# A change to a kernel

A Trainium2 kernel in raw Bass. Each change is traced through the code before it is run; then its result is given, and at the end why.

## The inputs

From the reference program:

~~~python
kernel_name = 'mk_seq_preln_d2_jaxref_r8_4b84d8'
~~~

The reference program's inputs, by name, type and shape:

~~~text
L0_attn_in_features: float32 [16, 256, 128]
L0_attn_Wq: float32 [128, 128]
L0_attn_Wk: float32 [128, 128]
L0_attn_Wv: float32 [128, 128]
L0_attn_Wo: float32 [128, 128]
L0_ffn_router_w: float32 [128, 8]
L0_ffn_router_b: float32 [8]
L0_ffn_w1: float32 [8, 128, 512]
L0_ffn_b1: float32 [8, 512]
L0_ffn_w2: float32 [8, 512, 128]
L0_ffn_b2: float32 [8, 128]
L1_attn_wq: float32 [64, 128]
L1_attn_wk: float32 [64, 128]
L1_attn_wv: float32 [64, 128]
L1_attn_wo: float32 [128, 64]
L1_ffn_w_gate: float32 [128, 8]
L1_ffn_b_gate: float32 [8]
L1_ffn_W1: float32 [8, 128, 512]
L1_ffn_b1: float32 [8, 512]
L1_ffn_W2: float32 [8, 512, 128]
L1_ffn_b2: float32 [8, 128]
~~~

## The kernel

This version passes the check below. Parts that the changes do not touch are left out, as marked.

~~~python
import concourse.bass as bass
from concourse import mybir
from concourse.alu_op_type import AluOpType as ALU
from contextlib import ExitStack
F32 = mybir.dt.float32
BF16 = mybir.dt.bfloat16
I32 = mybir.dt.int32
ACT = mybir.ActivationFunctionType
AX = mybir.AxisListType
P = 128
NSEQ, S, D = 16, 256, 128
TPS = S // P
NT = NSEQ * TPS
H, DH = 16, 8
NQ = H // 4
EPS = 1e-5
NPART = 3
# ... lines 18 to 20 left out
KS = NPART * NPART * DH
KM = KS + NPART
MASKED = -1e30
def counts(value):
    return not isinstance(value, int) or value > 0
def value(eng, v):
    return v if isinstance(v, int) else eng.to_reg(v)
def load_pack(nc, sp, t, dram, w):
    sp.dma_start(t[f"wpack{w}"][:, :, 0:PK], dram[f"wpack{w}"]).then_inc(t["packs_loaded"], 16)
    sp.dma_start(t[f"wpack{w}"][:, :, PK:PK + D], dram[f"b2r{w}"].unsqueeze(0).to_broadcast([P, E, D])).then_inc(t["packs_loaded"], 16)
# ... lines 31 to 34 left out
        stats, mean, rstd, tmp = t["stats"][:, start:NT, :], t["mean"][:, start:NT], t["rstd"][:, start:NT], t["ntmp"][:, :, start:NT]
# ... lines 36 to 60 left out
def causal_attention(nc, t, dram, scratch):
    NU = 12
    NB = 4
    LEAD = 3
    EARLY = LEAD * TPS
    WR, LD = 1, NPART + NPART * NPART
    x, mean, rstd = t["x"], t["mean"], t["rstd"]
    with ExitStack() as ctx:
        def sb(name, shape, dt):
            return ctx.enter_context(nc.sbuf_tensor(name, shape, dt))
        def sem(name):
            return ctx.enter_context(nc.semaphore(name))
        xn = sb("xn", [P, TPS, D], F32)
        xnT = [sb(f"xnT{i}", [D, S], F32) for i in range(NB)]
# ... lines 75 to 80 stand in the diff
        mparts = mpad[:, :, 0:NPART * H].rearrange("p s (a h) -> p s a h", h=H)
        mT = sb("mT", [NPART * H, S], BF16)
        pT = [sb(f"pT{u}", [P, 3 * 512], F32) for u in range(NQ)]
        oT = [sb(f"oT{i}", [P, NQ // 2, S], F32) for i in range(2)]
        rcp = sb("rcp", [P, TPS, H], F32)
        on = sb("on", [P, TPS, D], F32)
        turn = sb("turn", [P, NQ], F32)
        onT = sb("onT", [D, S], F32)
# ... lines 89 to 92 left out
        qst, kst, vaug = t["qst"], t["kst"], t["vaug"]
# ... lines 94 to 98 left out
        xn_ready, xnT_done, xnT_ready = sem("xn_ready"), sem("xnT_done"), sem("xnT_ready")
        qk_done, part1_ready, resid_ready = sem("qk_done"), sem("part1_ready"), sem("resid_ready")
        part2_ready, parts_ready = sem("part2_ready"), sem("parts_ready")
        parts_stored = [sem(f"parts_stored{i}") for i in range(2)]
        stack_loaded = [sem(f"stack_loaded{i}") for i in range(NB)]
        def transfers(c, r, n, k):
            return (c + (n - r)) * (k * 16 // n)
        unit_done, unit_reduced = sem("unit_done"), sem("unit_reduced")
        msplit, mparts_ready = sem("msplit"), sem("mparts_ready")
        mT_done, mT_ready, mrows_loaded = sem("mT_done"), sem("mT_ready"), sem("mrows_loaded")
        v_done, v_ready = sem("v_done"), sem("v_ready")
        scores_done, probs_ready, probs_causal, av_done, oT_ready = sem("scores_done"), sem("probs_ready"), sem("probs_causal"), sem("av_done"), sem("oT_ready")
        o_done, rcp_ready, on_ready = sem("o_done"), sem("rcp_ready"), sem("on_ready")
        onT_done, onT_ready, out_done, x_added = sem("onT_done"), sem("onT_ready"), sem("out_done"), sem("x_added")
# ... lines 113 to 118 stand in the diff
        r_xrT_done, r_xrT_ready, r_both_ready = sem("r_xrT_done"), sem("r_xrT_ready"), sem("r_both_ready")
        r_lg_done, r_lg_read, r_picked, r_ranked = sem("r_lg_done"), sem("r_lg_read"), sem("r_picked"), sem("r_ranked")
        r_rank_read, r_seated, scattered = sem("r_rank_read"), sem("r_seated"), t["scattered"]
# ... lines 122 to 126 left out
        def bank_of(c):
            return 1 - c % 2 if isinstance(c, int) and c < LEAD else 1
        def v_bank(c):
            return 0 if isinstance(c, int) and c == 0 else 1
# ... lines 131 to 136 stand in the diff
                body(b, b % NB, s1=b + LEAD < NSEQ, s2=b + 1 < NSEQ, s4=b > 0)
            tail(NSEQ - 1, (NSEQ - 1) % NB)
        @block.tensor
        def _(pe):
            def transpose_x(c, r, normed):
                pe.wait_ge(xn_ready, c + 1)
                if counts(normed):
                    pe.wait_ge(on_ready, normed * 2)
                if isinstance(c, int) and c == 0:
                    pe.wait_ge(ident_ready, 2)
                before = c - 1 if isinstance(c, int) and c < LEAD else c
                if counts(before):
# ... lines 149 to 152 left out
            def turn_rows(b, g, h, pair):
                first, n = half(g, h)
                i = first + 2 * pair
                if 2 * pair >= n:
                    return
                bank = 1 - pair
                pe.wait_ge(r_xr_ready, i + 2)
                pe.wait_ge(on_ready, 2 * b)
                if bank == 1:
                    pe.wait_ge(resid_ready, min(b + LEAD, NSEQ))
                for k in range(2):
                    last = nc.tensor.transpose(mix_ps[:, bank, S + k * P:S + (k + 1) * P], rxr[:, i + k, 0, 0:D], ident[:])
                last.then_inc(r_xrT_done, 1)
# ... lines 166 to 168 left out
            def logits(b, g, h):
                first, n = half(g, h)
                pe.wait_ge(r_xrT_ready, turned(b))
                pe.wait_ge(consts_loaded, 16 * 10)
                for k in range(n):
                    last = nc.tensor.matmul(mix_ps[:, 0, k * E:(k + 1) * E], rxrT[h][:, k * P:(k + 1) * P], t["wr0"][:],
                                            start=True, stop=True)
                last.then_inc(r_lg_done, 1)
            def rank(g):
# ... lines 178 to 180 left out
                nc.tensor.matmul(out.rearrange("p j e -> p (j e)"), t["before"][:], rpick[:, 0:J + 1, :].rearrange("p j e -> p (j e)"),
                                 start=True, stop=False, skip_group_check=True)
# ... lines 183 to 187 left out
            def project_qk(c, r):
# ... lines 189 to 195 left out
                nc.tensor.matmul(mix_ps[:, bank_of(c), S:2 * S], t["wk0"][:], xnT[r][:], start=True, stop=True).then_inc(qk_done, 1)
# ... lines 197 to 209 left out
            def unit(c, r, k):
                if k == 0:
                    pe.wait_ge(stack_loaded[r], transfers(c, r, NB, LD))
                if k == 1 and counts(c):
                    pe.wait_ge(mT_ready, c)
                if counts(c * NU + k - 1):
# ... lines 216 to 221 left out
                for j in range(n):
                    last = nc.tensor.matmul(bank[:, j, :], qst[r][0:KS, h0 + j, s * P:(s + 1) * P],
                                            kst[r][0:KS, h0 + j, 0:keys], start=False, stop=True, skip_group_check=True)
# ... lines 225 to 229 left out
                    last = nc.tensor.transpose(out[:, s * P:(s + 1) * P], mpad[:, s, :], identb[:])
                last.then_inc(mT_done, 1)
            def scores(c, r, u):
# ... lines 233 to 238 stand in the diff
                    keys = slice(0, P) if bk < 2 else slice(P, S)
                    if bk < 2:
                        for n in range(2):
                            h = head_of(u, 2 * bk + n)
                            last = nc.tensor.matmul(sc_ps[:, bk, n * S:(n + 1) * S], kst[r][0:KM, h, keys],
                                                    qst[r][0:KM, h, :], start=True, stop=True)
                    else:
                        for n in range(4):
                            last = nc.tensor.matmul(sc_ps[:, 2, n * P:(n + 1) * P], kst[r][0:KM, head_of(u, n), keys],
                                                    qst[r][0:KM, head_of(u, n), P:S], start=True, stop=True)
                last.then_inc(scores_done, 1)
            def values(c, r, u):
                if u == 0:
                    pe.wait_ge(v_ready, 2 * (c + 1))
                pe.wait_ge(probs_causal, c * NQ + u + 1)
                if u == 0 and counts(c):
                    pe.wait_ge(oT_ready, c)
                col = (u // 2) * S
                for j in range(4):
                    nc.tensor.matmul(av_ps[32 * j:32 * j + 32, col:col + S], vaug[r % 2][:, 0, head_of(u, j), :], pT[u][:, j * S:(j + 1) * S],
# ... lines 259 to 288 left out
            def prologue():
# ... lines 290 to 296 left out
                pe.wait_ge(mask_ready, 1)
# ... lines 298 to 360 left out
        def _(act):
            def copy_xT(c, r):
                act.wait_ge(xnT_done, c + 1)
                if counts(c - NB + 1):
                    act.wait_ge(v_done, c - NB + 1)
                if counts(c - NB + 1):
                    act.wait_ge(qk_done, c - NB + 1)
                nc.scalar.copy(xnT[r][:], mix_ps[:, bank_of(c), 0:S]).then_inc(xnT_ready, 1)
            def first_part(c, r):
                act.wait_ge(qk_done, c + 1)
                if counts(c - 1):
                    act.wait_ge(parts_stored[r % 2], transfers(c - 2, r % 2, 2, WR))
                nc.scalar.copy(parts[r % 2][:, :, 0, :], mix_ps[:, bank_of(c), :].rearrange("p (w s) -> p w s", w=2)).then_inc(part1_ready, 1)
            def copy_mT(c, r):
                act.wait_ge(mT_done, c + 1)
                if counts(c * 16):
                    act.wait_ge(mrows_loaded, c * 16)
                nc.scalar.copy(mT[:], max_ps[:, 0, :].bitcast(BF16)[0:NPART * H, 0:S]).then_inc(mT_ready, 1)
            def exp(c, u):
                act.wait_ge(scores_done, c * NQ + u + 1)
                if counts((c - 1) * NQ + u + 1):
                    act.wait_ge(av_done, (c - 1) * NQ + u + 1)
                nc.scalar.activation(pT[u][:], sc_ps[:].rearrange("p a s -> p (a s)"), ACT.Exp,
                                     scale=float(DH) ** -0.5).then_inc(probs_ready, 1)
            def take_oT(c, r):
                act.wait_ge(av_done, NQ * (c + 1))
                nc.scalar.copy(oT[r % 2][:].rearrange("p u s -> p (u s)"), av_ps[:]).then_inc(oT_ready, 1)
            def copy_onT(c):
# ... lines 389 to 391 left out
                nc.scalar.copy(onT[:], mix_ps[:, 0, 0:S]).then_inc(onT_ready, 1)
# ... lines 393 to 397 left out
            def take_rows(g, h, pair):
                first, n = half(g, h)
                i = first + 2 * pair
                if 2 * pair >= n:
                    return
                act.wait_ge(r_xrT_done, i // 2 + 1)
                if 2 * g + h >= 2:
                    act.wait_ge(r_lg_done, 2 * g + h - 1)
                nc.scalar.copy(rxrT[h][:, 2 * pair * P:(2 * pair + 2) * P], mix_ps[:, 1 - pair, S:2 * S]).then_inc(r_xrT_ready, 1)
# ... lines 407 to 410 left out
            def take_v(c, r):
                act.wait_ge(v_done, c + 1)
                if counts(NQ * (c - 1)):
                    act.wait_ge(av_done, NQ * (c - 1))
                pairs = vaug[r % 2][:].rearrange("p s (g i) w -> p (s g) i w", i=2)
                for i in range(2):
                    nc.scalar.copy(pairs[:, :, i, (DH + 1) * i:(DH + 1) * i + DH],
                                   mix_ps[:, v_bank(c), 0:S].rearrange("p (g i d) -> p g i d", i=2, d=DH)[:, :, i, :]).then_inc(v_ready, 1)
            def standard_deviations(n, tiles):
                act.wait_ge(var_ready, n)
                nc.scalar.activation(ntmp[:, 4, tiles], ntmp[:, 3, tiles], ACT.Sqrt, bias=t["eps"][:]).then_inc(std_ready, 1)
# ... lines 422 to 433 stand in the diff
                standard_deviations(2, slice(EARLY, NT))
                copy_mT(0, 0)
            def body(b, r, s1=True, s2=True, s4=True):
                g, at = stage(b)
                if s4:
                    take_oT(b - 1, (r - 1) % NB)
# ... lines 440 to 446 left out
                if s1:
                    copy_xT(b + LEAD, (r + LEAD) % NB)
                if at == "B":
                    take_rows(g, 0, 0)
                if at == "C":
                    take_rows(g, 1, 0)
# ... lines 453 to 471 left out
        def _(dve):
# ... lines 473 to 477 left out
            def scales(n, first, end):
# ... lines 479 to 494 left out
            def normalise(c):
                if counts(c):
                    dve.wait_ge(xnT_done, c)
                for s in range(TPS):
                    i = c * TPS + s
                    last = nc.vector.tensor_scalar(xn[:, s, :], x[:, bass.ds(i, 1), :].rearrange("p a d -> p (a d)"),
                                                   mean[:, bass.ds(i, 1)], rstd[:, bass.ds(i, 1)], ALU.subtract, ALU.mult)
                last.then_inc(xn_ready, 1)
            def residual(c, r):
                dve.wait_ge(part1_ready, c + 1)
                if counts(c):
                    dve.wait_ge(parts_ready, c)
# ... lines 507 to 532 left out
            def normalise_o(c):
# ... lines 534 to 537 left out
                nc.vector.reciprocal(rcp[:].rearrange("p s (g i) -> p s g i", i=2), o[:, :, :, :, DH]).then_inc(rcp_ready, 1)
# ... lines 539 to 545 left out
            def add_x(c):
                dve.wait_ge(out_done, c + 1)
                xs = x[:, bass.ds(c * TPS, TPS), :].rearrange("p s d -> p (s d)")
                nc.vector.tensor_tensor(xs, mix_ps[:, 0, S:2 * S], xs, ALU.add).then_inc(x_added, 1)
# ... lines 550 to 554 left out
            def link(ins):
                done[0] += 1
                ins.then_inc(r_step, 1)
                dve.wait_ge(r_step, done[0])
# ... lines 559 to 583 left out
            def take_logits(g, h):
                first, n = half(g, h)
                dve.wait_ge(r_lg_done, 2 * g + h + 1)
                nc.vector.tensor_tensor(rlg[:, 4 * h:4 * h + n, :], mix_ps[:, 0, 0:n * E].rearrange("p (t e) -> p t e", e=E),
                                        t["br0"][:].unsqueeze(1).to_broadcast([P, n, E]), ALU.add).then_inc(r_lg_read, 1)
                dve.wait_ge(r_lg_read, 2 * g + h + 1)
# ... lines 590 to 621 left out
            def seat(g):
                first, n = ROUTED[g]
                J = 2 * n
                link(nc.vector.tensor_tensor(rplace[:, 0:J, :], rplace[:, 0:J, :], rpick[:, 0:J, :], ALU.mult))
                link(nc.vector.reduce_sum(rposf[:, 0:J], rplace[:, 0:J, :], axis=AX.X))
                nc.vector.tensor_copy(rseats[:, :, first:first + n], rposf[:, 0:J].rearrange("p (k t) -> p k t", k=2)).then_inc(r_seated, 1)
                dve.wait_ge(r_seated, g + 1)
            def prologue():
# ... lines 630 to 634 left out
                for va in vaug:
                    for i in range(2):
                        nc.vector.memset(va[:].rearrange("p s (g i) w -> p (s g) i w", i=2)[:, :, i, (DH + 1) * i + DH:(DH + 1) * i + DH + 1], 1.0).then_inc(vaug_ready, 1)
# ... lines 638 to 652 left out
                nc.vector.tensor_copy(t["before"][:], t["tri"][:, 0:P])
# ... lines 654 to 718 left out
        def _(pool):
            def other_parts(c, r):
                pool.wait_ge(part2_ready, c + 1)
                nc.gpsimd.tensor_tensor(parts[r % 2][:, :, 2, :], resid[:], parts[r % 2][:, :, 1, :],
                                        ALU.subtract).then_inc(parts_ready, 1)
            def drop_future(c, u):
                pool.wait_ge(probs_ready, c * NQ + u + 1)
                nc.gpsimd.tensor_tensor(turn[:, u:u + 1], t["eps"][:], t["eps"][:], ALU.add)
                square = pT[u][:, 0:4 * S].rearrange("p (h q) -> p h q", q=S)[:, :, 0:P]
                nc.gpsimd.affine_select(out=square, in_=square, compare_op=ALU.is_ge, fill=0.0, base=0,
                                        pattern=[[0, 4], [1, P]], channel_multiplier=-1)
                square = pT[u][:, 4 * S:4 * S + 4 * P].rearrange("p (h q) -> p h q", q=P)
                nc.gpsimd.affine_select(out=square, in_=square, compare_op=ALU.is_ge, fill=0.0, base=0,
                                        pattern=[[0, 4], [1, P]], channel_multiplier=-1).then_inc(probs_causal, 1)
            def scatter(g, lo, hi):
                first, n = ROUTED[g]
                for m in range(lo, min(hi, 2 * n)):
                    k, i = m // n, first + m % n
                    pool.wait_ge(r_seated, g + 1)
                    pool.wait_ge(r_xr_ready, first + n)
                    if k == 1:
# ... lines 740 to 745 stand in the diff
                pool.wait_ge(blank, 3)
                for name in ("ident", "identb"):
                    nc.gpsimd.affine_select(out=t[name][:], in_=t[name][:], compare_op=ALU.not_equal, fill=1.0,
# ... lines 749 to 767 stand in the diff
                drop_future(b, 1)
                if at == "C" and g:
                    scatter(g - 1, 10, 11)
                drop_future(b, 2)
                if s1:
                    other_parts(b + LEAD, (r + LEAD) % NB)
# ... lines 774 to 784 left out
        def _(sp):
            def store_parts(c, r):
                p = r % 2
                ready, readers = value(sp, c + 1), value(sp, transfers(c - 2, (r - 2) % NB, NB, LD))
                sp.wait_ge(parts_ready, ready)
                if counts(readers):
                    sp.wait_ge(stack_loaded[(r - 2) % NB], readers)
                sp.dma_start(scratch[p].rearrange("w a d h s -> (d h) (w a) s"), parts[p][:].rearrange("p w a s -> p (w a) s")
                             ).then_inc(parts_stored[p], 16)
            def load_rows(c, r):
                ready = value(sp, c + 1)
# ... lines 796 to 818 stand in the diff
                for name in ("wq0", "wk0"):
                    sp.dma_start(t[name][:], dram[name]).then_inc(wqk_loaded, 16)
                sp.dma_start(x[:, EARLY:NT, :], xv[:, EARLY:NT, :]).then_inc(x_rest, 16)
                for name in ("wv0", "wo0"):
                    sp.dma_start(t[name][:], dram[name]).then_inc(wvo_loaded, 16)
                for name in ("wr0", "wr1", "wq1", "wkv1", "wo1", "cst", "tri", "ids"):
                    sp.dma_start(t[name][:], dram[name]).then_inc(consts_loaded, 16)
                for name in ("br0", "br1"):
# ... lines 827 to 835 stand in the diff
                if s1:
                    store_parts(b + LEAD, (r + LEAD) % NB)
                if s2:
                    load_rows(b + 1, (r + 1) % NB)
                if s1:
                    load_stack(b + LEAD, (r + LEAD) % NB, b + 2)
# ... lines 842 to 844 left out
CAP = NT * P
RT = P
NTHR = CAP // RT
REGION = CAP + RT
PK = 2 * FF + FC
NOWHERE = 1 << 20
def n_tiles(slots):
    return 2 * (((slots * NT * P - E) // RT + E + 1) // 2)
# ... lines 853 to 856 left out
    tcmp, tl, ends, past, here, ef, first, row, left, padf = b
# ... lines 858 to 879 left out
    link(nc.vector.scalar_tensor_tensor(out=row[:], in0=ef[:], scalar=float(REGION), in1=row[:], op0=ALU.mult, op1=ALU.add))
# ... lines 881 to 895 left out
def route(nc, t, slots, w, dram, start, GT, NG):
    J = slots * GT
    cuts = (0, (GT + 1) // 2, GT)
    x, mean, rstd, cst = t["x"], t["mean"], t["rstd"], t["cst"]
    rev, region = cst[:, 0:E], cst[:, E + NTHR + n_tiles(2):2 * E + NTHR + n_tiles(2)]
    gates = t["gates"]
    with ExitStack() as ctx:
        def sb(name, shape, dt):
            return ctx.enter_context(nc.sbuf_tensor(f"{name}_{w}", shape, dt))
        def ps(name, shape):
            return ctx.enter_context(nc.psum_tensor(f"{name}_{w}", shape, F32))
        def sem(name):
            return ctx.enter_context(nc.semaphore(name))
# ... lines 909 to 921 left out
        scattered, counted = t["scattered"], sem("counted")
        xr_ready, both_ready, xT_done, xT_ready = sem("xr_ready"), sem("both_ready"), sem("xT_done"), sem("xT_ready")
        lg_done, lg_read, picked, ranked, rank_read = sem("lg_done"), sem("lg_read"), sem("picked"), sem("ranked"), sem("rank_read")
        seated, gate_in, gate_exp, step = sem("seated"), sem("gate_in"), sem("gate_exp"), sem("step")
# ... lines 926 to 934 left out
        def _(dve):
            done = [0]
            def link(ins):
                done[0] += 1
                ins.then_inc(step, 1)
                dve.wait_ge(step, done[0])
            def normalise(g):
                par = g
                for k in range(GT):
                    i = start + g * GT + k
                    nc.vector.tensor_scalar(xr[par][:, k, 0, 0:D], x[:, i, :], mean[:, i:i + 1], rstd[:, i:i + 1],
                                            ALU.subtract, ALU.mult).then_inc(xr_ready, 1)
# ... lines 947 to 952 left out
            def choose(g):
# ... lines 954 to 967 left out
            def seat(g):
                ts = slice(start + g * GT, start + (g + 1) * GT)
                dve.wait_ge(ranked, g + 1)
                link(nc.vector.tensor_tensor(place[:], rank_ps[:, 0:J, :], filled[:].unsqueeze(1).to_broadcast([P, J, E]), ALU.add))
                link(nc.vector.tensor_tensor(place[:], place[:], pick[:, 0:J, :], ALU.mult))
                nc.vector.tensor_tensor(filled[:], rank_ps[:, J, :], filled[:], ALU.add).then_inc(rank_read, 1)
                link(nc.vector.reduce_sum(posf[:], place[:], axis=AX.X))
                nc.vector.tensor_copy(seats[:, :, ts], posf[:].rearrange("p (k t) -> p k t", k=slots)).then_inc(seated, 1)
                dve.wait_ge(seated, g + 1)
                dve.wait_ge(rank_read, g + 1)
# ... lines 978 to 1001 left out
        def _(act):
            for g in range(NG):
                for h in range(2):
                    n, rows = 2 * g + h, (cuts[h + 1] - cuts[h]) * P
# ... lines 1006 to 1008 left out
                    nc.scalar.copy(xrT[h][:, 0:rows], xT_ps[h][:, 0:rows]).then_inc(xT_ready, 1)
# ... lines 1010 to 1018 left out
        def _(pe):
            def logits(g):
# ... lines 1021 to 1036 left out
            def rank(g):
# ... lines 1038 to 1041 left out
                nc.tensor.matmul(rank_ps[:].rearrange("p j e -> p (j e)"), t["before"][:], pick[:].rearrange("p j e -> p (j e)"),
                                 start=True, stop=False, skip_group_check=True)
# ... lines 1044 to 1067 left out
def experts(nc, t, slots, w, ys):
    NI, pads, tidx, queue = n_tiles(slots) // 2, t["pads"], t["tidx"], t["queue"]
    ident, wpack = t["ident"], t[f"wpack{w}"]
    with ExitStack() as ctx:
        def sb(name, shape, n=2, dt=F32):
            return [ctx.enter_context(nc.sbuf_tensor(f"{name}{i}_{w}", shape, dt)) for i in range(n)]
        def ps(name, shape):
            return ctx.enter_context(nc.psum_tensor(f"{name}_{w}", shape, F32))
        def sem(name):
            return ctx.enter_context(nc.semaphore(name))
# ... lines 1078 to 1083 left out
        xt_loaded = [sem(f"xt_loaded{i}") for i in range(4)]
        y_stored = t[f"y_stored{w}"]
        xT_done, xT_ready, w_ready = sem("xT_done"), sem("xT_ready"), sem("w_ready")
        go_ready = sem("go_ready")
        h_done, hT_ready, y_done, y_ready = sem("h_done"), sem("hT_ready"), sem("y_done"), sem("y_ready")
# ... lines 1089 to 1118 left out
        def _(sp):
            def load(i, r):
                rows = [sp.value_load(tidx[0:1, 1, bass.ds(i * 2 + s, 1)], min_val=0, max_val=E * REGION - RT) for s in range(2)]
# ... lines 1122 to 1125 left out
                for s in range(2):
                    sp.dma_start(xt[r][:, s, :], queue[bass.ds(rows[s], RT), :]).then_inc(xt_loaded[r], 16)
            sp.wait_ge(t["scattered"], 16 * NT * (2 + w))
# ... lines 1129 to 1238 left out
def combine(nc, t, ys, out):
    x, gates = t["x"], t["gates"]
    NCH = 8
# ... lines 1242 to 1244 left out
    with ExitStack() as ctx:
        back = ctx.enter_context(nc.sbuf_tensor("last_back", [P, NT, D], F32))
        loaded = t["loaded"]
        added, stored = ctx.enter_context(nc.semaphore("last_added")), ctx.enter_context(nc.semaphore("stored"))
        block = ctx.enter_context(nc.Block())
        @block.sync
        def _(sp):
            wait_results(sp, t, 1, 1)
            for c in range(NCH):
                sp.dma_start(back[:, c * CT:(c + 1) * CT, :], ys_v[0, c]).then_inc(loaded[c], 16)
            for c in range(NCH):
                sp.wait_ge(added, (c + 1) * CT)
                sp.dma_start(out_v[c], x[:, c * CT:(c + 1) * CT, :]).then_inc(stored, 16)
            sp.wait_ge(stored, 16 * NCH)
        @block.vector
        def _(dve):
            for i in range(NT):
                if i % CT == 0:
                    dve.wait_ge(loaded[i // CT], 48)
# ... lines 1264 to 1275 stand in the diff
    ys_v = ys.rearrange("(k c t p) d -> k c p t d", k=2, c=NCH, p=P)
    o = E + NTHR + n_tiles(2)
    region = cst[:, o:o + E]
    with ExitStack() as ctx:
        def sb(name, shape, dt=F32):
            return ctx.enter_context(nc.sbuf_tensor(f"{name}_1", shape, dt))
        def ps(name):
            return ctx.enter_context(nc.psum_tensor(f"{name}_1", [P, 512], F32))
        def sem(name):
            return ctx.enter_context(nc.semaphore(f"{name}_1"))
        back = sb("back", [P, 2, NT, D])
        AT, B = sb("AT", [D, D]), sb("B", [D, D])
        xn = [sb(f"xn{i}", [P, TPS, D]) for i in range(2)]
        xnT = [sb(f"xnT{i}", [D, S]) for i in range(2)]
        g_sb, t1, m_sb = [sb(f"g{i}", [D, D]) for i in range(2)], [sb(f"t1{i}", [D, D]) for i in range(2)], [sb(f"m{i}", [D, D]) for i in range(2)]
        shift = sb("shift", [P, NT])
        xrT = [sb(f"xrT{i}", [D, 512]) for i in range(2)]
        lg, gexp, gsum = sb("lg", [P, NT, E]), sb("gexp", [P, NT, E]), sb("gsum", [P, NT])
# ... lines 1294 to 1297 left out
        weighed, added, combined, step = sem("weighed"), sem("added"), sem("combined"), sem("step")
        var_ready, std_ready, shift_ready = sem("var_ready"), sem("std_ready"), sem("shift_ready")
        ab_done, ab_ready = sem("ab_done"), sem("ab_ready")
        xn_ready, g_done, xg_ready, t1_done, t1_ready = sem("xn_ready"), sem("g_done"), sem("xg_ready"), sem("t1_done"), sem("t1_ready")
        m_done, m_ready, o_done, x_added = sem("m_done"), sem("m_ready"), sem("o_done"), sem("x_added")
        xr_ready, xrT_done, xrT_ready, lg_done, lg_read = sem("xr_ready"), sem("xrT_done"), sem("xrT_ready"), sem("lg_done"), sem("lg_read")
        picked, ranked, seated = sem("picked"), sem("ranked"), sem("seated")
        counted, gate_in, gate_exp = sem("counted"), sem("gate_in"), sem("gate_exp")
        block = ctx.enter_context(nc.Block())
# ... lines 1307 to 1318 stand in the diff
        @block.sync
        def _(sp):
            wait_results(sp, t, 2, 0)
            for c in range(NCH):
# ... lines 1323 to 1327 left out
        def _(pool):
# ... lines 1329 to 1332 left out
            def scatter(j):
                g = [n for n, (first, k) in enumerate(LATER) if first <= j < first + k][0]
                pool.wait_ge(seated, g + 1)
                pool.wait_ge(xr_ready, j + 1)
                scatter_rows(nc, t, scattered, 0, j)
            for c in range(AHEAD):
                add(c)
            sent = 0
# ... lines 1341 to 1347 stand in the diff
                scatter(j)
        @block.scalar
        def _(act):
            def weigh(c):
                for j in range(TPS * c, TPS * c + TPS):
                    if j % CT == 0:
                        act.wait_ge(loaded[j // CT], 32)
                    nc.scalar.mul(back[:, 0, j, :], back[:, 0, j, :], gates[:, 0, j:j + 1]).then_inc(weighed, 1)
            def deviations(n, first, k):
                act.wait_ge(var_ready, n + 1)
                nc.scalar.activation(ntmp[:, 4, first:first + k], ntmp[:, 3, first:first + k], ACT.Sqrt, bias=t["eps"][:]).then_inc(std_ready, 1)
            def take_xg(i):
                act.wait_ge(g_done, i + 1)
                if i >= 2:
                    act.wait_ge(o_done, i - 1)
                nc.scalar.copy(xnT[i % 2][:], x_ps[:, 0:S])
                nc.scalar.copy(g_sb[i % 2][:], g_ps[:, 0:D]).then_inc(xg_ready, 1)
            def take_m(i):
                act.wait_ge(m_done, i + 1)
                if i >= 2:
                    act.wait_ge(o_done, i - 1)
                nc.scalar.copy(m_sb[i % 2][:], m_ps[:, 0:D]).then_inc(m_ready, 1)
# ... lines 1370 to 1374 left out
            def route_rows(h):
                g, first, n = halves[h]
# ... lines 1377 to 1379 left out
            def take_rows(h):
                g, first, n = halves[h]
                act.wait_ge(xrT_done, h + 1)
                if h >= 2:
                    act.wait_ge(lg_done, h - 1)
                nc.scalar.copy(xrT[h % 2][:, 0:n * P], xr_ps[:, 0:n * P]).then_inc(xrT_ready, 1)
            act.wait_ge(ab_done, 1)
            nc.scalar.copy(AT[:], t1_ps[:, 0:D])
            nc.scalar.mul(B[:], m_ps[:, 0:D], (3.0 / DL) ** 0.5).then_inc(ab_ready, 1)
# ... lines 1389 to 1411 stand in the diff
                    route_rows(h)
            act.wait_ge(gate_in, 1)
            nc.scalar.activation(gexp[:], gexp[:], ACT.Exp).then_inc(gate_exp, 1)
        @block.tensor
        def _(pe):
# ... lines 1417 to 1443 left out
            def turn_rows(h):
                g, first, n = halves[h]
                pe.wait_ge(xr_ready, first + n)
                if h:
                    pe.wait_ge(xrT_ready, h)
                for k in range(n):
                    last = nc.tensor.transpose(xr_ps[:, k * P:(k + 1) * P], rxr[:, first + k, 0, 0:D], ident[:])
                last.then_inc(xrT_done, 1)
            def logits(h):
                g, first, n = halves[h]
                pe.wait_ge(xrT_ready, h + 1)
                if h:
                    pe.wait_ge(lg_read, h)
                for k in range(n):
                    last = nc.tensor.matmul(lg_ps[:, k * E:(k + 1) * E], xrT[h % 2][:, k * P:(k + 1) * P], t["wr1"][:], start=True, stop=True)
                last.then_inc(lg_done, 1)
            def rank(g):
                J = LATER[g][1]
                pe.wait_ge(picked, g + 1)
                out = rank_ps[:, 0:(J + 1) * E].rearrange("p (j e) -> p j e", e=E)
                nc.tensor.matmul(out.rearrange("p j e -> p (j e)"), t["before"][:], pick[:, 0:J + 1, :].rearrange("p j e -> p (j e)"),
                                 start=True, stop=False, skip_group_check=True)
                for j in range(J):
                    last = nc.tensor.matmul(out[:, j + 1:J + 1, :], t["onesb"][:], pick[:, j:j + 1, :].to_broadcast([P, J - j, E]),
                                            start=False, stop=(j == J - 1), skip_group_check=True)
                last.then_inc(ranked, 1)
            nc.tensor.matmul(t1_ps[:, 0:D], t["wkv1"][:, 0:D], t["wq1"][:], start=True, stop=True)
            nc.tensor.matmul(m_ps[:, 0:D], t["wkv1"][:, D:2 * D], t["wo1"][:], start=True, stop=True).then_inc(ab_done, 1)
# ... lines 1472 to 1489 stand in the diff
            def link(ins):
                done[0] += 1
                ins.then_inc(step, 1)
                dve.wait_ge(step, done[0])
            def over_e(a):
                return a.unsqueeze(2).to_broadcast([P, a.shape[1], E])
            def combine_rows(c):
                for j in range(TPS * c, TPS * c + TPS):
                    dve.wait_ge(added, j + 1)
                    nc.vector.scalar_tensor_tensor(out=x[:, j, :], in0=back[:, 1, j, :], scalar=gates[:, 1, j:j + 1],
                                                   in1=x[:, j, :], op0=ALU.mult, op1=ALU.add).then_inc(combined, 1)
                for j in range(TPS * c, TPS * c + TPS):
                    dve.wait_ge(combined, j + 1)
                    last = nc.vector.bn_stats(stats[:, j, :], x[:, j, :])
                return last
            def scales(first, n):
                ts = slice(first, first + n)
# ... lines 1507 to 1515 left out
            def inverse(n, first, k):
                dve.wait_ge(std_ready, n + 1)
                link(nc.vector.reciprocal(rstd[:, first:first + k], ntmp[:, 4, first:first + k]))
            def normalise(i):
                if i >= 2:
                    dve.wait_ge(g_done, i - 1)
                for s in range(TPS):
                    j = i * TPS + s
                    last = nc.vector.tensor_scalar(xn[i % 2][:, s, :], x[:, j, :], mean[:, j:j + 1], rstd[:, j:j + 1], ALU.subtract, ALU.mult)
                last.then_inc(xn_ready, 1)
            def add_x(i):
                dve.wait_ge(o_done, i + 1)
                xs = x[:, i * TPS:(i + 1) * TPS, :].rearrange("p s d -> p (s d)")
                nc.vector.tensor_tensor(xs, o_ps[:, 0:S], xs, ALU.add).then_inc(x_added, 1)
# ... lines 1530 to 1533 left out
            def shifts(g):
                first, n = LATER[g]
                ts = slice(first, first + n)
                nc.vector.scalar_tensor_tensor(out=shift[:, ts], in0=mean[:, ts], scalar=-1.0, in1=rstd[:, ts],
                                               op0=ALU.mult, op1=ALU.mult).then_inc(shift_ready, 1)
            def take_logits(h):
                g, first, n = halves[h]
                dve.wait_ge(lg_done, h + 1)
                nc.vector.tensor_tensor(lg[:, first:first + n, :], lg_ps[:, 0:n * E].rearrange("p (t e) -> p t e", e=E),
                                        t["br1"][:].unsqueeze(1).to_broadcast([P, n, E]), ALU.add).then_inc(lg_read, 1)
                dve.wait_ge(lg_read, h + 1)
            def choose(g):
# ... lines 1546 to 1553 left out
                if g and n < LATER[g - 1][1]:
# ... lines 1555 to 1557 left out
            def seat(g):
                first, n = LATER[g]
                ranks = rank_ps[:, 0:(n + 1) * E].rearrange("p (j e) -> p j e", e=E)
                dve.wait_ge(ranked, g + 1)
                link(nc.vector.tensor_tensor(place[:, 0:n, :], ranks[:, 0:n, :], filled[:].unsqueeze(1).to_broadcast([P, n, E]), ALU.add))
                nc.vector.tensor_tensor(filled[:], ranks[:, n, :], filled[:], ALU.add)
                link(nc.vector.tensor_tensor(place[:, 0:n, :], place[:, 0:n, :], pick[:, 0:n, :], ALU.mult))
                link(nc.vector.reduce_sum(posf[:, 0:n], place[:, 0:n, :], axis=AX.X))
                nc.vector.tensor_copy(rseats[:, 0, first:first + n], posf[:, 0:n]).then_inc(seated, 1)
                dve.wait_ge(seated, g + 1)
            nc.vector.memset(pick[:], 0.0)
            link(nc.vector.tensor_copy(filled[:], region))
            combine_rows(0)
            link(combine_rows(1))
# ... lines 1572 to 1610 stand in the diff
            link(nc.vector.reduce_sum(gsum[:], gexp[:], axis=AX.X))
            nc.vector.reciprocal(gates[:, 0, :], gsum[:])
def program(nc, dram):
    ys = nc.dram_tensor("expert_rows", (2 * NT * P, D), F32).ap()
    scratch = [nc.dram_tensor(f"parts_scratch{i}", (2, NPART, DH, H, S), BF16).ap() for i in range(2)]
    with ExitStack() as ctx:
# ... lines 1617 to 1627 left out
        alloc(ctx, ("x", [P, NT, D], F32), ("stats", [P, NT, 6], F32), ("mean", [P, NT], F32), ("rstd", [P, NT], F32),
              ("ntmp", [P, 5, NT], F32), ("eps", [P, 1], F32), ("ident", [P, P], F32), ("identb", [P, P], BF16),
# ... lines 1630 to 1634 left out
        with ExitStack() as c1:
            alloc(c1, ("wq0", [D, D], F32), ("wk0", [D, D], F32), ("wv0", [D, D], F32), ("wo0", [D, D], F32),
                  ("mask_qk", [P, 4, P], BF16))
            t["qst"] = [c1.enter_context(nc.sbuf_tensor(f"qst{i}", [P, H, S], BF16)) for i in range(4)]
            t["kst"] = [c1.enter_context(nc.sbuf_tensor(f"kst{i}", [P, H, S], BF16)) for i in range(4)]
            t["vaug"] = [c1.enter_context(nc.sbuf_tensor(f"vaug{i}", [P, TPS, H, 32], F32)) for i in range(2)]
# ... lines 1641 to 1687 left out
~~~

## The check

Each version is built for the chip and then run in the instruction-level simulator with its race detector on. The run must end, and the outputs must be finite and agree with the reference within bounds. A version can fail by a data race, a semaphore race, a deadlock, NaN or inf, wrong values, a read of memory that it has not written, or a refusal by the build. The simulator fills memory that was never written with NaN and refuses most reads of bytes that still belong to an earlier tile.

## Change 1, to the kernel above

~~~diff
--- before.py
+++ after.py
@@ -75,6 +75,7 @@
         parts = [sb(f"parts{i}", [P, 2, NPART, S], BF16) for i in range(2)]
         idle = sb("idle", [P, 1], F32)
         resid = sb("resid", [P, 2, S], F32)
+        ones_row = sb("ones_row", [NPART, P], BF16)
         mx = sb("mx", [P, TPS, H], F32)
         mres = sb("mres", [P, TPS, H], F32)
         mpad = sb("mpad", [P, TPS, P], BF16)
@@ -113,6 +114,7 @@
         stats_done = sem("stats_done")
         x_early, x_rest, wqk_loaded, wvo_loaded, consts_loaded = sem("x_early"), sem("x_rest"), sem("wqk_loaded"), sem("wvo_loaded"), sem("consts_loaded")
         blank, ident_ready, mask_ready, ones_ready, vaug_ready, eps_ready = sem("blank"), sem("ident_ready"), sem("mask_ready"), sem("ones_ready"), sem("vaug_ready"), sem("eps_ready")
+        ones_loaded = sem("ones_loaded")
         scaling, var_ready, std_ready = sem("scaling"), sem("var_ready"), sem("std_ready")
         stats, ntmp = t["stats"], t["ntmp"]
         r_step, r_var_ready, r_std_ready, r_xr_ready = sem("r_step"), sem("r_var_ready"), sem("r_std_ready"), sem("r_xr_ready")
@@ -131,6 +133,22 @@
         def unit_heads(k):
             return (0, 4 * k, 4) if k < 4 else (1, 2 * (k - 4), 2)
         block = ctx.enter_context(nc.Block())
+        def stack_free(eng, c, r, shifted):
+            stored, read = transfers(c, r % 2, 2, WR), NQ * (c - 3)
+            eng.wait_ge(parts_stored[r % 2], stored)
+            if counts(shifted):
+                eng.wait_ge(mrows_loaded, shifted * 16)
+            if counts(read):
+                eng.wait_ge(scores_done, read)
+        def load_keys(eng, c, r):
+            for i in range(NPART):
+                rows = slice(NPART * i * DH, NPART * (i + 1) * DH)
+                eng.dma_start(kst[r][rows, :, :], scratch[r % 2][1].rearrange("a d h s -> (a d) (h s)")).then_inc(stack_loaded[r], 16)
+        def load_queries(eng, c, r):
+            for i in range(NPART):
+                for a in range(NPART):
+                    rows = slice((NPART * i + a) * DH, (NPART * i + a + 1) * DH)
+                    eng.dma_start(qst[r][rows, :, :], scratch[r % 2][0, i].rearrange("d h s -> d (h s)")).then_inc(stack_loaded[r], 16)
         def run(eng, body, prologue, tail):
             prologue()
             for b in range(NSEQ):
@@ -233,6 +251,8 @@
                 if u == 0:
                     pe.wait_ge(stack_loaded[r], transfers(c, r, NB, LD))
                     pe.wait_ge(mrows_loaded, (c + 1) * 16)
+                    if c == 0:
+                        pe.wait_ge(ones_loaded, 16 * NB)
                 if counts(c * NQ + u):
                     pe.wait_ge(probs_ready, c * NQ + u)
                 for bk in range(3):
@@ -422,12 +442,18 @@
             def prologue():
                 act.wait_ge(eps_ready, 1)
                 nc.scalar.activation(idle[:], t["eps"][:], ACT.Sqrt)
+                act.wait_ge(ones_ready, 1)
+                for c in range(NB):
+                    act.dma_start(kst[c][KS:KM, :, :].rearrange("a h s -> a (h s)").rearrange("a (n k) -> a n k", k=P),
+                                  ones_row[:].unsqueeze(1).to_broadcast([NPART, H * S // P, P])).then_inc(ones_loaded, 16)
                 standard_deviations(1, slice(0, EARLY))
                 copy_xT(0, 0)
                 copy_xT(1, 1)
                 first_part(0, 0)
                 first_part(1, 1)
                 copy_xT(2, 2)
+                stack_free(act, 0, 0, 0)
+                load_queries(act, 0, 0)
                 act.wait_ge(vaug_ready, 6)
                 take_v(0, 0)
                 first_part(2, 2)
@@ -740,6 +766,7 @@
                         pool.wait_ge(r_both_ready, 2 * g + 2)
                     scatter_rows(nc, t, scattered, k, i)
             def prologue():
+                nc.gpsimd.memset(ones_row[:], 1.0).then_inc(ones_ready, 1)
                 nc.gpsimd.memset(ident[:], 0.0).then_inc(blank, 1)
                 nc.gpsimd.memset(identb[:], 0.0).then_inc(blank, 1)
                 nc.gpsimd.memset(t["mask_qk"][:], 0.0).then_inc(blank, 1)
@@ -749,19 +776,8 @@
                                             base=0, pattern=[[-1, P]], channel_multiplier=1).then_inc(ident_ready, 1)
                 nc.gpsimd.affine_select(out=t["mask_qk"][:], in_=t["mask_qk"][:], compare_op=ALU.is_ge, fill=MASKED,
                                         base=0, pattern=[[0, 4], [-1, P]], channel_multiplier=1).then_inc(mask_ready, 1)
-                pool.wait_ge(mask_ready, 1)
-                for c in range(2):
-                    nc.gpsimd.memset(kst[c][64:96, :, :], 1.0).then_inc(ones_ready, 1)
-                pool.wait_ge(ones_ready, 2)
-                other_parts(0, 0)
-                other_parts(1, 1)
-                pool.wait_ge(parts_ready, 2)
-                nc.gpsimd.memset(kst[2][64:96, :, :], 1.0).then_inc(ones_ready, 1)
-                pool.wait_ge(ones_ready, 3)
-                other_parts(2, 2)
-                pool.wait_ge(parts_ready, 3)
-                nc.gpsimd.memset(kst[3][64:96, :, :], 1.0).then_inc(ones_ready, 1)
-                pool.wait_ge(ones_ready, 4)
+                for c in range(LEAD):
+                    other_parts(c, c)
             def body(b, r, s1=True, s2=True, s4=True):
                 g, at = stage(b)
                 drop_future(b, 0)
@@ -796,23 +812,9 @@
                 sp.wait_ge(mT_ready, ready)
                 sp.dma_start(qst[r][KS:KM, :, :], mT[:]).then_inc(mrows_loaded, 16)
             def load_stack(c, r, shifted=0):
-                p = r % 2
-                stored, read = value(sp, transfers(c, p, 2, WR)), value(sp, NQ * (c - 3))
-                rows = value(sp, shifted * 16)
-                sp.wait_ge(parts_stored[p], stored)
-                if isinstance(c, int) and c < NB:
-                    sp.wait_ge(ones_ready, c + 1)
-                if counts(rows):
-                    sp.wait_ge(mrows_loaded, rows)
-                if counts(read):
-                    sp.wait_ge(scores_done, read)
-                for i in range(NPART):
-                    rows = slice(NPART * i * DH, NPART * (i + 1) * DH)
-                    sp.dma_start(kst[r][rows, :, :], scratch[p][1].rearrange("a d h s -> (a d) (h s)")).then_inc(stack_loaded[r], 16)
-                for i in range(NPART):
-                    for a in range(NPART):
-                        rows = slice((NPART * i + a) * DH, (NPART * i + a + 1) * DH)
-                        sp.dma_start(qst[r][rows, :, :], scratch[p][0, i].rearrange("d h s -> d (h s)")).then_inc(stack_loaded[r], 16)
+                stack_free(sp, c, r, shifted)
+                load_keys(sp, c, r)
+                load_queries(sp, c, r)
             def prologue():
                 xv = dram["x"].rearrange("(t p) d -> p t d", p=P)
                 sp.dma_start(x[:, 0:EARLY, :], xv[:, 0:EARLY, :]).then_inc(x_early, 16)
@@ -827,9 +829,10 @@
                     sp.dma_start(t[name][:], dram[name].to_broadcast([P, E])).then_inc(consts_loaded, 16)
                 store_parts(0, 0)
                 store_parts(1, 1)
-                load_stack(0, 0)
+                stack_free(sp, 0, 0, 0)
+                load_keys(sp, 0, 0)
+                load_stack(1, 1)
                 store_parts(2, 2)
-                load_stack(1, 1)
                 load_rows(0, 0)
                 load_stack(2, 2)
             def body(b, r, s1=True, s2=True, s4=True):
@@ -1264,12 +1267,12 @@
                 nc.vector.scalar_tensor_tensor(out=x[:, i, :], in0=back[:, i, :], scalar=gates[:, 0, i:i + 1],
                                                in1=x[:, i, :], op0=ALU.mult, op1=ALU.add).then_inc(added, 1)
 DL = 64
-SCALED = ((0, 2), (2, 2), (4, 4), (8, 4), (12, 4))
+SCALED = ((0, 2), (2, 4), (6, 4), (10, 3), (13, 3))
 LATER = ((0, 8), (8, 8), (16, 4), (20, 4), (24, 4), (28, 4))
 def bridge(nc, t, dram, ys):
-    NCH, AHEAD = 8, 4
+    NCH, AHEAD = 8, 6
     CT = NT // NCH
-    LAST = 5
+    LAST = 4
     x, mean, rstd, stats, ntmp, ident = t["x"], t["mean"], t["rstd"], t["stats"], t["ntmp"], t["ident"]
     gates, top, filled, cst = t["gates"], t["top"], t["filled"], t["cst"]
     rxr, rseats, scattered, loaded = t["rxr"], t["rseats"], t["scattered"], t["loaded"]
@@ -1307,12 +1310,10 @@
         closes = {n + k - 1 - AHEAD: i for i, (n, k) in enumerate(SCALED) if n + k > AHEAD}
         routed = {(first + n) // TPS: i for i, (first, n) in enumerate(LATER)}
         halves = [(g, first + h, 4) for g, (first, n) in enumerate(LATER) for h in range(0, n, 4)]
-        def turns(i):
-            return [h for h, (g, first, n) in enumerate(halves) if sum(LATER[g]) // TPS + 2 + (first - LATER[g][0]) // 4 == i]
         def rows_at(i):
-            return turns(i + 1)
+            return [h for h, (g, first, n) in enumerate(halves) if sum(LATER[g]) // TPS + 1 + (first - LATER[g][0]) // 4 == i]
         def choices(i):
-            return [g for g, (first, n) in enumerate(LATER) if (first + n) // TPS + 2 + n // 4 == i]
+            return [g for g, (first, n) in enumerate(LATER) if (first + n) // TPS + 1 + n // 4 == i]
         def roots(i):
             return 2 + sum(c < i for c in closes) + sum(a < i for a in routed)
         SLOTS = NSEQ + 1 + LAST
@@ -1341,7 +1342,7 @@
             for i in range(SLOTS):
                 if i + AHEAD < NSEQ:
                     add(i + AHEAD)
-                while sent < NT and sent < 2 * (i - 8):
+                while sent < NT and sent < 2 * (i - 7) and i + AHEAD < NSEQ:
                     scatter(sent)
                     sent += 1
             for j in range(sent, NT):
@@ -1389,23 +1390,23 @@
             weigh(0)
             weigh(1)
             deviations(0, 0, 4)
-            weigh(2)
-            weigh(3)
-            deviations(1, 4, 4)
+            for c in range(2, AHEAD + 1):
+                weigh(c)
+            deviations(1, 4, 8)
             for i in range(SLOTS):
+                for h in rows_at(i - 1):
+                    take_rows(h)
+                if i < NSEQ:
+                    take_xg(i)
+                if 0 <= i - 1 < NSEQ:
+                    take_m(i - 1)
                 if i - 1 in closes:
                     n, k = SCALED[closes[i - 1]]
                     deviations(roots(i - 1), TPS * n, TPS * k)
                 if i - 1 in routed:
                     deviations(roots(i - 1), *LATER[routed[i - 1]])
-                if i + AHEAD < NSEQ:
-                    weigh(i + AHEAD)
-                if i < NSEQ:
-                    take_xg(i)
-                if 0 <= i - 1 < NSEQ:
-                    take_m(i - 1)
-                for h in turns(i):
-                    take_rows(h)
+                if i + AHEAD + 1 < NSEQ:
+                    weigh(i + AHEAD + 1)
                 if i < NSEQ:
                     take_t1(i)
                 for h in rows_at(i):
@@ -1472,18 +1473,18 @@
             for i in range(SLOTS):
                 if i < NSEQ:
                     turn(i)
+                for h in rows_at(i - 1):
+                    logits(h)
+                for g in choices(i - 1):
+                    rank(g)
                 if 0 <= i - 1 < NSEQ:
                     second_product(i - 1)
-                for h in turns(i):
-                    turn_rows(h)
                 if i < NSEQ:
                     first_product(i)
-                for h in turns(i):
-                    logits(h)
                 if 0 <= i - 1 < NSEQ:
                     outputs(i - 1)
-                for g in choices(i):
-                    rank(g)
+                for h in rows_at(i):
+                    turn_rows(h)
         @block.vector
         def _(dve):
             done = [0]
@@ -1572,39 +1573,40 @@
             scales(0, 4)
             combine_rows(2)
             inverse(0, 0, 4)
-            link(combine_rows(3))
-            scales(4, 4)
+            normalise(0)
+            for c in range(3, AHEAD):
+                last = combine_rows(c)
+            link(last)
+            scales(4, 8)
             for i in range(SLOTS):
                 if i == 1:
-                    inverse(1, 4, 4)
+                    inverse(1, 4, 8)
+                if i + 1 < NSEQ:
+                    normalise(i + 1)
+                if i + AHEAD < NSEQ:
+                    last = combine_rows(i + AHEAD)
+                for h in rows_at(i - 1):
+                    take_logits(h)
+                for g in choices(i - 1):
+                    seat(g)
                 if i - 1 in closes:
                     n, k = SCALED[closes[i - 1]]
                     inverse(roots(i - 1), TPS * n, TPS * k)
-                if i < NSEQ:
-                    normalise(i)
                 if i - 1 in routed:
                     inverse(roots(i - 1), *LATER[routed[i - 1]])
                     shifts(routed[i - 1])
-                for g in choices(i - 1):
-                    seat(g)
-                for h in turns(i - 1):
-                    take_logits(h)
-                for g in choices(i):
-                    choose(g)
-                if i + AHEAD < NSEQ:
-                    last = combine_rows(i + AHEAD)
-                    if i in closes:
-                        link(last)
-                        n, k = SCALED[closes[i]]
-                        scales(TPS * n, TPS * k)
+                if i in closes:
+                    link(last)
+                    n, k = SCALED[closes[i]]
+                    scales(TPS * n, TPS * k)
                 if 0 <= i - 1 < NSEQ:
                     last = add_x(i - 1)
                     if i in routed:
                         link(last)
                         dve.wait_ge(xn_ready, i)
                         scales(*LATER[routed[i]])
-            for g in choices(SLOTS - 1):
-                seat(g)
+                for g in choices(i):
+                    choose(g)
             nc.vector.tensor_tensor(gexp[:], lg[:], over_e(top[:, 0, :]), ALU.subtract).then_inc(gate_in, 1)
             tables(nc, dve, t, 1, bufs, link, counted)
             dve.wait_ge(gate_exp, 1)
~~~

### Trace

**Step 1, the hunks in order.**
- Allocation: `ones_row`, [3, 128] BF16, 256 bytes a partition. Semaphore `ones_loaded`.
- `load_stack` is split into `stack_free`, `load_keys` and `load_queries`, which take an engine.
- PE `scores`: a wait on `ones_loaded` for c = 0.
- ACT prologue: four DMAs into `kst[c][72:75]`, then `stack_free` and `load_queries(act, 0, 0)`.
- Pool prologue: one memset of `ones_row`; the four kst memsets and their waits go; `other_parts` runs in a loop.
- SP prologue: `load_keys(0)`, then `load_stack(1, 1)`, now before `store_parts(2, 2)`.
- Bridge constants: `SCALED`, `AHEAD` 6, `LAST` 4; `turns` goes; `choices` is one slot earlier.
- Pool scatter pacing; ACT, PE and DVE slot bodies reordered.

**Step 2, the ones rows.** Are rows 72:75 of kst written before they are read? Destination: 16·256 elements viewed as [3, 32, 128]; source: `ones_row` broadcast to [3, 32, 128], BF16 on both sides, so no cast is asked of the ACT queue. The memset increments `ones_ready` and ACT waits for 1. Four DMAs give 64, and PE waits `16 * NB` = 64 before the first read of `kst[r][0:KM]`. `unit` reads rows 0:KS only. Key loads write rows 0:72, disjoint from 72:75, so the removed SP wait on `ones_ready` ordered nothing that remains. Sound.

**Step 3, the split stack load.** Two queues now increment `stack_loaded[0]`. `transfers(0, 0, 4, 12)` = 4·48 = 192, which is 12 DMAs of 16, so only the full sum meets it. The next increments, for c = 4, follow `scores_done >= 4`, and PE passed 192 before that. `store_parts(2, 2)` waits for 192 on `stack_loaded[0]`, so scratch 0 is not overwritten under the ACT reads.

Does SP or ACT block for ever? ACT waits `parts_stored[0] >= 16` after `first_part(0)` and `first_part(1)`; that store needs `parts_ready` 1, hence `residual(0)`, hence part 1, already issued. The older `first_part(2, 2)` waits for the same value. `load_stack(1, 1)` needs `parts_stored[1] >= 16`, from `store_parts(1, 1)` ahead of it. The PE and DVE prologues are partly left out; the printed lines show no cycle.

**Step 4, Pool prologue.** Does `other_parts(2, 2)` overwrite `parts[0]` during the store? It waits `part2_ready` 3, which follows `first_part(2)` and its wait on `parts_stored[0]`. Ordered.

**Step 5, bridge tables by hand.** `closes`: (6,4) gives 3, (10,3) gives 6, (13,3) gives 9; so {3, 6, 9}. `routed`: slots 4, 8, 10, 12, 14, 16. The two sets do not meet, so `roots` gives 2 to 10 without repeats. `rows_at`: h0..h7 at 5, 6, 9, 10, 11, 13, 15, 17. `choices`: 7, 11, 12, 14, 16, 18. `SLOTS` = 21, and the last `seat` falls in slot 19. Everything is served.

**Step 6, scales before normalise.** DVE slot i normalises i+1. Chunks 2..5: inverse in slot 1, ahead of `normalise(2)`. Chunks 6..9: inverse in slot 4, used in slot 5. Chunks 10..12: slot 7, used in slot 9. Chunks 13..15: slot 10, used in slot 12. In time. `normalise(i + 1)` waits `g_done >= i`, given by PE in slot i-1, so no loop arises there.

**Step 7, cross-engine slots.** Row half h0: `shifts(0)` in DVE slot 5, `route_rows` and `turn_rows` at the end of slot 5, `take_rows` first in ACT slot 6, `logits` in PE slot 6, `take_logits` in DVE slot 6. Pool slot 8 issues `add(14)`, then scatters rows 0 and 1, needing `seat(0)`, in DVE slot 8 after `combine_rows(14)`. `add(15)` follows in slot 9. ACT weighs chunk 11 in slot 4. No cycle.

**Step 8, the deferred link.** `last = combine_rows(i + AHEAD)` now sits near the top of the slot, while `link(last)` comes further down, under `if i in closes`. `link` does `done[0] += 1`, `ins.then_inc(step, 1)`, `dve.wait_ge(step, done[0])`. Does another `link` come between? Then the count assigned to `last` is later than the position of its increment.

Slot 3: i-1 = 2 is in no table. Slot 6: i-1 = 5 brings only `take_logits(0)`, which uses `lg_read`, not `step`. Slot 9: i-1 = 8 is in `routed`, so `inverse(roots(8), 8, 8)` and `shifts(1)` stand between `combine_rows(15)` and `link(last)`.

Let `step` stand at d-1 on entry to that part. `link(reciprocal)` sets done = d and waits `step >= d`. Then `link(last)` attaches an increment to the `bn_stats` of tile 31, issued before the reciprocal. In execution `bn_stats` raises `step` to d, and the reciprocal to d+1. The wait for d is met by `bn_stats` alone.

**Step 9, what that exposes.** The next instruction, in `shifts(1)`, reads `in1=rstd[:, ts]` for tiles 8..15, exactly the bytes `nc.vector.reciprocal(rstd[:, first:first + k], ...)` writes. Its only fence was the wait for d. Does queue order on the same engine save it? The Trainium skill's Vector engine page says the drain does not make a same-engine read-after-write safe without a semaphore or an intervening op, and nothing stands between these two but that wait. The wait for d+1 comes after `shifts`. The two accesses are unordered.

Is it rather a semaphore race? Both increments come from one in-order engine, and `combine_rows` uses the same pattern with `combined`: two increments, then partial waits. The value d is always `bn_stats`; the fault is the missing order on `rstd`.

**Step 10, remaining places.** The prologue `link(last)` directly follows its loop, and `link(last)` after `add_x` is immediate. `seat(1)` in slot 12 precedes `choose(2)` there. Nothing further.

**Step 11, weighing.** One fault stands: in slot 9 the reciprocal into `rstd[:, 8:16]` and the read in `shifts(1)` lack an order, whatever the schedule. The attention half looks sound. The race detector should report it as a data race before values matter.

Verdict before the run: it fails with a data race (chance of passing: 6 in 100).

### Result

The version failed with a data race.

~~~text
RaceCondition: Single-core race (core 0)
READ(rstd) without proper synchronization with prior op WRITE(rstd) which is DVE instruction #962, but this READ is only synchronized with DVE instructions through #961.
Prior Instruction I-8834 : DVE Reciprocal wait:S[std_ready_1]>=6 out=[dt.float32@rstd_set+8:[[32, 128], [1, 8]]] in=[dt.float32@ntmp_set+136:[[160, 128], [1, 8]]]  update:S[step_1]++1
Current Instruction I-8836 : DVE TensorScalarPtr wait:S[step_1]>=32 out=[dt.float32@shift_1_set+8:[[32, 128], [1, 8]]] in=[dt.float32@mean_set+8:[[32, 128], [1, 8]], -1, dt.float32@rstd_set+8:[[32, 128], [1, 8]]] op0=AluOpType.mult reverse0=False op1=AluOpType.mult reverse1=False apply_transpose=False is_tensor_scalar_addr=False is_scalar_tensor_tensor=True is_tensor_tensor_scan=False negate_second_output=False  update:S[shift_ready_1]++1
~~~

## Trying a fix

Steps 8 and 9 found this fault. The Reciprocal is instruction #962, waiting `std_ready_1` >= 6, which is roots(8) + 1. The reader waits only `step_1` >= 32, met by the `bn_stats` increment at #961. The increment must be attached before `inverse` counts its own link.

~~~diff
--- before.py
+++ after.py
@@ -1586,4 +1586,6 @@
                 if i + AHEAD < NSEQ:
                     last = combine_rows(i + AHEAD)
+                    if i in closes:
+                        link(last)
                 for h in rows_at(i - 1):
                     take_logits(h)
@@ -1597,5 +1599,4 @@
                     shifts(routed[i - 1])
                 if i in closes:
-                    link(last)
                     n, k = SCALED[closes[i]]
                     scales(TPS * n, TPS * k)
~~~

`link(last)` now directly follows its `bn_stats`, so counts and increments agree again and the wait before `shifts(1)` covers the reciprocal. All of slots 3, 6 and 9 satisfy `i + AHEAD < NSEQ`, so no link is lost, and `scales` still starts after its statistics. The earlier wait needs only work already issued and closes no cycle. What remains is a later race or wrong values from the reordered slots 10 to 20, which the first failure would have hidden. Chance of passing: 84 in 100.

The patched version passed the check.

The pass confirms that the moved `link(last)` removes the race, and that slots 10 to 20 hold no fault this check reports; a chip was not run. The patch cures the fault. It gives up the deferral: in slots 3, 6 and 9 the Vector queue waits for `bn_stats` before what follows. "The increment must be attached before `inverse`" is too strong: a semaphore of its own for the reciprocal would also order the read.

## Why change 1 failed

The deciding rule comes from the code: a wait in `link` covers its own instruction only if no instruction issued earlier is linked later. Before change 1, `link(last)` directly followed `combine_rows`, so count and queue place agreed.

A chip could be harmed: the Trainium skill's Vector engine page says the drain makes no same-engine read-after-write safe, and no instruction that the datapath executes stands between. A chip was not run.

The trace in hindsight. The forecast was right, by the true cause. Steps 8 and 9 decided it, and they hold. With d = 32 their count agrees with the message, and `roots(8)` recounts to 2 + 2 + 1 = 5, so `inverse` there waits for 6.

Step 3 left the partly unprinted PE and DVE prologues open, step 4 rested on the unprinted `part2_ready` increment, and steps 6 and 7 on unprinted lines of `turn` and `add`. The patched version keeps all of these parts and passes, so under the simulator they hold. Step 9's choice of a data race over a semaphore race is settled by the message.

To carry over. When a helper hands out semaphore counts at call time but attaches the increment to an instruction issued earlier, list every call of that helper between the two, in each slot where the tables make the branches coincide. Any such call shifts its wait onto the wrong instruction.
